# A change to a kernel

A Trainium2 kernel in Tile for eight cores. Each change is traced through the code before it is run; then its result is given, and at the end why.

## The inputs

From the reference program:

~~~python
kernel_name = 'mk_xattn_ffn_d1_seqx_r4_8b2873'
~~~

The reference program's inputs, by name, type and shape, before any split over the cores:

~~~text
x: bfloat16 [32, 128, 256]
ctx_768: bfloat16 [32, 128, 192]
L0_xattn_Wq: bfloat16 [256, 256]
L0_xattn_bq: bfloat16 [256]
L0_xattn_Wk: bfloat16 [192, 256]
L0_xattn_bk: bfloat16 [256]
L0_xattn_Wv: bfloat16 [192, 256]
L0_xattn_bv: bfloat16 [256]
L0_xattn_Wo: bfloat16 [256, 256]
L0_xattn_bo: bfloat16 [256]
L0_ffn_clip_x: bfloat16 [1]
L0_ffn_clip_down: bfloat16 [1]
L0_ffn_w_gate: bfloat16 [704, 256]
L0_ffn_w_up: bfloat16 [704, 256]
L0_ffn_w_down: bfloat16 [256, 704]
~~~

## The kernel

This version passes the check below. Lines that stand in the diff are not repeated here, as marked.

~~~python
import numpy as np
import concourse.tile as tile
from concourse import bass, mybir
F32 = mybir.dt.float32
BF16 = mybir.dt.bfloat16
I8 = mybir.dt.int8
# ... lines 7 to 303 stand in the diff
                eng.dma_start(out=out[4 * r : 4 * r + 4].rearrange("b q c -> q b c"), in_=every[:, r, :, :])
~~~

## The check

Each version is built for the chip and then run in the instruction-level simulator with its race detector on. The run must end, and the outputs must be finite and agree with the reference within bounds. A version can fail by a data race, a semaphore race, a deadlock, NaN or inf, wrong values, a read of memory that it has not written, or a refusal by the build. The simulator fills memory that was never written with NaN and refuses most reads of bytes that still belong to an earlier tile. Tile gives a tile its slot at its first write; tiles of one tag take their slots in the order in which the code first writes them, while other ready work may be reordered; a deadlock over slots is found when the kernel is built.

## Change 1, to the kernel above

~~~diff
--- before.py
+++ after.py
@@ -7,297 +7,503 @@
 AF = mybir.ActivationFunctionType
 OP = mybir.AluOpType
 AX = mybir.AxisListType
+ET = mybir.EngineType
 GROUPS = [list(range(8))]
 B, T, C, CK, H, D, I = 4, 128, 256, 192, 16, 16, 704
 NT = B * T
+IR = I // 8
+HR = C // 8
+ITILES = [(t, 128) for t in range(5)] + [(5, 64)]
 MAGIC = 12582912.0
 EPS = 1e-5
-ITILES = [(t, 128) for t in range(5)] + [(5, 64)]
 def input_shard_spec():
     ax = ("core_a", "core_b", "hbm")
-    return {"x": (ax, None, None), "ctx_768": (ax, None, None)}
+    return {
+        "x": (ax, None, None),
+        "ctx_768": (ax, None, None),
+        "L0_ffn_w_gate": (ax, None),
+        "L0_ffn_w_up": (ax, None),
+        "L0_ffn_w_down": (ax, None),
+    }
 def kernel(tc, ins, outs):
     nc = tc.nc
     out = outs[0]
     from contextlib import ExitStack
-    es = ExitStack()
-    with es:
+    V, A, P, PE = nc.vector, nc.scalar, nc.gpsimd, nc.tensor
+    with ExitStack() as es:
         cst = es.enter_context(tc.sbuf_pool(name="cst", bufs=1))
         sb = es.enter_context(tc.sbuf_pool(name="sb", bufs=1))
         wk = es.enter_context(tc.sbuf_pool(name="wk", bufs=3))
-        xt = cst.tile([128, B, C], BF16, name="xt")
-        ct = cst.tile([128, B, CK], BF16, name="ct")
+        es.enter_context(tc.manual_schedule(engines={ET.PE, ET.Activation, ET.DVE, ET.Pool, ET.SP}))
+        xt = [cst.tile([128, 2, C], BF16, name=f"xt{h}") for h in range(2)]
+        ct = [cst.tile([128, 2, CK], BF16, name=f"ct{h}") for h in range(2)]
         wq = cst.tile([128, 2, C], BF16, name="wq")
-        wk_a = cst.tile([128, C], BF16, name="wk_a")
-        wk_b = cst.tile([64, C], BF16, name="wk_b")
-        wv_a = cst.tile([128, C], BF16, name="wv_a")
-        wv_b = cst.tile([64, C], BF16, name="wv_b")
+        bq = cst.tile([1, C], BF16, name="bq")
+        wk_ = cst.tile([97, 2, C], BF16, name="wk_")
+        wv_ = cst.tile([97, 2, C], BF16, name="wv_")
         wo = cst.tile([128, 2, C], BF16, name="wo")
-        bo_bc = cst.tile([128, C], BF16, name="bo_bc")
-        bcol = cst.tile([128, 3, 2], BF16, name="bcol")
+        bo = cst.tile([1, C], BF16, name="bo")
         clips = cst.tile([1, 2], BF16, name="clips")
-        wg = cst.tile([128, 6, C], BF16, name="wg")
-        wu = cst.tile([128, 6, C], BF16, name="wu")
-        wd = cst.tile([128, 2, I], BF16, name="wd")
-        nc.sync.dma_start(out=xt[:], in_=ins["x"].rearrange("b q c -> q b c"))
-        nc.scalar.dma_start(out=ct[:], in_=ins["ctx_768"].rearrange("b q c -> q b c"))
+        wgu = cst.tile([IR, 2, C], BF16, name="wgu")
+        wd = cst.tile([HR, I], BF16, name="wd")
+        A.dma_start(out=ct[0][:], in_=ins["ctx_768"][0:2].rearrange("b q c -> q b c"))
+        nc.sync.dma_start(out=xt[0][:], in_=ins["x"][0:2].rearrange("b q c -> q b c"))
+        A.dma_start(out=wk_[0:96, :, :], in_=ins["L0_xattn_Wk"].rearrange("(t p) n -> p t n", p=96))
+        nc.sync.dma_start(out=wk_[96:97, 1, :], in_=ins["L0_xattn_bk"][None, :])
         nc.sync.dma_start(out=wq[:], in_=ins["L0_xattn_Wq"].rearrange("(t p) n -> p t n", p=128))
-        nc.scalar.dma_start(out=wk_a[:], in_=ins["L0_xattn_Wk"][0:128, :])
-        nc.sync.dma_start(out=wk_b[:], in_=ins["L0_xattn_Wk"][128:192, :])
-        for j, n in enumerate(("bq", "bk", "bv")):
-            nc.gpsimd.dma_start(out=bcol[:, j, :], in_=ins["L0_xattn_" + n].rearrange("(t p) -> p t", p=128))
-        nc.sync.dma_start(out=wv_a[:], in_=ins["L0_xattn_Wv"][0:128, :])
-        nc.sync.dma_start(out=wv_b[:], in_=ins["L0_xattn_Wv"][128:192, :])
+        nc.sync.dma_start(out=bq[:], in_=ins["L0_xattn_bq"][None, :])
+        nc.sync.dma_start(out=wv_[0:96, :, :], in_=ins["L0_xattn_Wv"].rearrange("(t p) n -> p t n", p=96))
+        nc.sync.dma_start(out=wv_[96:97, 1, :], in_=ins["L0_xattn_bv"][None, :])
+        nc.sync.dma_start(out=ct[1][:], in_=ins["ctx_768"][2:4].rearrange("b q c -> q b c"))
+        nc.sync.dma_start(out=xt[1][:], in_=ins["x"][2:4].rearrange("b q c -> q b c"))
         nc.sync.dma_start(out=wo[:], in_=ins["L0_xattn_Wo"].rearrange("(t p) n -> p t n", p=128))
-        nc.sync.dma_start(out=bo_bc[:], in_=ins["L0_xattn_bo"][:].partition_broadcast(128))
-        nc.sync.dma_start(out=clips[:, 0:1], in_=ins["L0_ffn_clip_x"][None, :])
-        nc.sync.dma_start(out=clips[:, 1:2], in_=ins["L0_ffn_clip_down"][None, :])
-        for w, n in ((wg, "gate"), (wu, "up")):
-            nc.sync.dma_start(out=w[:, 0:5, :], in_=ins["L0_ffn_w_" + n][0:640, :].rearrange("(t p) c -> p t c", p=128))
-            nc.sync.dma_start(out=w[0:64, 5, :], in_=ins["L0_ffn_w_" + n][640:704, :])
-        nc.sync.dma_start(out=wd[:], in_=ins["L0_ffn_w_down"].rearrange("(t p) i -> p t i", p=128))
+        nc.sync.dma_start(out=bo[:], in_=ins["L0_xattn_bo"][None, :])
+        A.preload_act_table_set("natural_log_exp_and_others")
         ident = cst.tile([128, 128], BF16, name="ident")
         identf = cst.tile([128, 128], F32, name="identf")
         mask = cst.tile([128, 2], F32, name="mask")
-        ones_row = cst.tile([1, 128], F32, name="ones_row")
+        warm = cst.tile([128, 512], BF16, name="warm")
         eps_t = cst.tile([128, 1], F32, name="eps_t")
-        mk = np.zeros((128, 2), np.float32)
-        mk[:, 0] = (np.arange(128) % 32) < 16
-        mk[:, 1] = 1 - mk[:, 0]
-        nc.sync.dma_start(out=mask[:], in_=nc.inline_tensor(mk, name="headmask")[:])
-        nc.sync.dma_start(out=identf[:], in_=nc.inline_tensor(np.eye(128, dtype=np.float32), name="eye")[:])
-        nc.vector.tensor_copy(ident[:], identf[:])
-        nc.vector.memset(ones_row[:], 1.0)
-        nc.vector.memset(eps_t[:], EPS)
-        ksc = cst.tile([1, 2], F32, name="ksc")
-        nc.scalar.activation(ksc[:], clips[:], AF.Exp, scale=-1.0)
-        nc.vector.tensor_scalar(ksc[:], ksc[:], 127.0, 127.0, OP.mult, OP.add)
-        nc.vector.reciprocal(ksc[:], ksc[:])
-        qb = cst.tile([128, 2], F32, name="qb")
-        kb = cst.tile([128, 2, 2], F32, name="kb")
-        vb = cst.tile([128, 2], F32, name="vb")
-        nc.vector.tensor_scalar(qb[:], bcol[:, 0, :], 0.25, None, OP.mult)
-        for par in range(2):
-            nc.vector.tensor_scalar(kb[:, :, par], bcol[:, 1, :], mask[:, par : par + 1], None, OP.mult)
-        nc.vector.tensor_copy(vb[:], bcol[:, 2, :])
-        def rstd_of(rs, mv):
-            nc.scalar.activation(rs, mv, AF.Ln, bias=eps_t[:])
-            nc.scalar.activation(rs, rs, AF.Exp, scale=-0.5)
+        ones_b = cst.tile([1, 256], BF16, name="ones_b")
+        cT = sb.tile([97, 2, NT], BF16, name="cT")
+        Va = sb.tile([128, B, H, D + 1], BF16, name="Va")
+        P.memset(ident[:], 0.0)
+        P.affine_select(ident[:], ident[:], [[-1, 128]], OP.not_equal, 1.0, 0, 1)
+        V.memset(warm[:], 0.0)
+        V.memset(cT[96:97, :, :], 1.0)
+        V.memset(eps_t[:], EPS)
+        V.memset(ones_b[:], 1.0)
+        V.tensor_reduce(
+            mask[:], ident[:].rearrange("p (g a e) -> p a g e", g=4, a=2), AX.XY, OP.add
+        )
+        P.memset(Va[:, :, :, D : D + 1], 1.0)
+        P.dma_start(out=wgu[:, 0, :], in_=ins["L0_ffn_w_gate"][:, :])
+        P.dma_start(out=wgu[:, 1, :], in_=ins["L0_ffn_w_up"][:, :])
+        P.dma_start(out=wd[:], in_=ins["L0_ffn_w_down"][:, :])
+        P.dma_start(out=clips[:, 0:1], in_=ins["L0_ffn_clip_x"][None, :])
+        P.dma_start(out=clips[:, 1:2], in_=ins["L0_ffn_clip_down"][None, :])
+        P.tensor_copy(identf[:], ident[:])
         xn = sb.tile([128, B, C], BF16, name="xn")
         xnT = sb.tile([128, 2, NT], BF16, name="xnT")
-        cT_a = sb.tile([128, NT], BF16, name="cT_a")
-        cT_b = sb.tile([64, NT], BF16, name="cT_b")
         QT = sb.tile([128, 2, NT], BF16, name="QT")
         Km = sb.tile([128, 2, 2, NT], BF16, name="Km")
-        Va = sb.tile([128, B, H, D + 1], BF16, name="Va")
-        nc.gpsimd.memset(Va[:, :, :, D : D + 1], 1.0)
         st1 = sb.tile([128, B, 6], F32, name="st1")
         mv1 = sb.tile([128, B, 2], F32, name="mv1")
         rs1 = sb.tile([128, B], F32, name="rs1")
-        for b in range(B):
-            nc.vector.bn_stats(st1[:, b, :], xt[:, b, :])
-            nc.vector.bn_aggr(mv1[:, b, :], st1[:, b, :])
-        rstd_of(rs1[:], mv1[:, :, 1])
-        for b in range(B):
-            nc.vector.tensor_scalar(xn[:, b, :], xt[:, b, :], mv1[:, b, 0:1], rs1[:, b : b + 1], OP.subtract, OP.mult)
-        with tc.psum_pool(name="ps0", bufs=1) as ps0:
-            cps = ps0.tile([128, 2, NT], BF16, name="cps")
-            for b in range(B):
-                nc.tensor.transpose(cps[:, 0, b * T : (b + 1) * T], ct[:, b, 0:128], ident[:])
-                nc.tensor.transpose(cps[0:64, 1, b * T : (b + 1) * T], ct[:, b, 128:192], ident[:])
-            nc.vector.tensor_copy(cT_a[:], cps[:, 0, :])
-            nc.vector.tensor_copy(cT_b[:], cps[0:64, 1, :])
-            xps = ps0.tile([128, 2, NT], BF16, name="xps")
-            for b in range(B):
-                for t in range(2):
-                    nc.tensor.transpose(xps[:, t, b * T : (b + 1) * T], xn[:, b, t * 128 : (t + 1) * 128], ident[:])
-            nc.vector.tensor_copy(xnT[:], xps[:])
-            for t in range(2):
-                kp = ps0.tile([128, NT], F32, name="kp", bufs=2)
-                cs = slice(t * 128, (t + 1) * 128)
-                nc.tensor.matmul(kp[:], lhsT=wk_a[:, cs], rhs=cT_a[:], start=True, stop=False)
-                nc.tensor.matmul(kp[:], lhsT=wk_b[:, cs], rhs=cT_b[:], start=False, stop=True)
-                for par in range(2):
-                    nc.scalar.activation(Km[:, t, par, :], kp[:], AF.Identity, bias=kb[:, t, par : par + 1], scale=mask[:, par : par + 1])
-            for t in range(2):
-                qp = ps0.tile([128, NT], F32, name="qp", bufs=2)
-                cs = slice(t * 128, (t + 1) * 128)
-                for kt in range(2):
-                    nc.tensor.matmul(qp[:], lhsT=wq[:, kt, cs], rhs=xnT[:, kt, :], start=kt == 0, stop=kt == 1)
-                nc.scalar.activation(QT[:, t, :], qp[:], AF.Identity, bias=qb[:, t : t + 1], scale=0.25)
-            for g in range(2):
-                vp = ps0.tile([128, 2, C], F32, name="vp", bufs=2)
-                for bb in range(2):
-                    b = 2 * g + bb
-                    ts = slice(b * T, (b + 1) * T)
-                    nc.tensor.matmul(vp[:, bb, :], lhsT=cT_a[:, ts], rhs=wv_a[:], start=True, stop=False)
-                    nc.tensor.matmul(vp[:, bb, :], lhsT=cT_b[:, ts], rhs=wv_b[:], start=False, stop=True)
-                nc.vector.tensor_copy(
-                    Va[:, 2 * g : 2 * g + 2, :, 0:D], vp[:].rearrange("p b (h d) -> p b h d", d=D)
-                )
-        wgq = sb.tile([128, 6, C], BF16, name="wgq")
-        wuq = sb.tile([128, 6, C], BF16, name="wuq")
-        wdq = sb.tile([128, 2, I], BF16, name="wdq")
-        am_w = sb.tile([128, 14], F32, name="am_w")
-        inv_w = sb.tile([128, 14], F32, name="inv_w")
-        sc_w = sb.tile([128, 14], F32, name="sc_w")
-        nc.vector.memset(am_w[:], 1.0)
-        for w, o in ((wg, 0), (wu, 6)):
-            nc.vector.tensor_reduce(am_w[:, o : o + 5], w[:, 0:5, :], AX.X, OP.max, apply_absolute_value=True)
-            nc.vector.tensor_reduce(am_w[0:64, o + 5 : o + 6], w[0:64, 5, :], AX.X, OP.max, apply_absolute_value=True)
-        nc.vector.tensor_reduce(am_w[:, 12:14], wd[:], AX.X, OP.max, apply_absolute_value=True)
-        nc.vector.tensor_scalar(sc_w[:], am_w[:], 1.0 / 127.0, None, OP.mult)
-        nc.vector.reciprocal(inv_w[:], sc_w[:])
-        for w, q, o, tl in (
-            (wg, wgq, 0, [(t, n, C) for t, n in ITILES]),
-            (wu, wuq, 6, [(t, n, C) for t, n in ITILES]),
-            (wd, wdq, 12, [(0, 128, I), (1, 128, I)]),
-        ):
-            for t, n, f in tl:
-                tmp = wk.tile([128, I], F32, name="wtmp")
-                nc.gpsimd.tensor_scalar(tmp[0:n, 0:f], w[0:n, t, :], inv_w[0:n, o + t : o + t + 1], MAGIC, OP.mult, OP.add)
-                s2 = 1.0 if o < 12 else sc_w[0:n, o + t : o + t + 1]
-                nc.gpsimd.tensor_scalar(q[0:n, t, :], tmp[0:n, 0:f], -MAGIC, s2, OP.add, OP.mult)
-        wgT = sb.tile([128, 2, I], BF16, name="wgT")
-        wuT = sb.tile([128, 2, I], BF16, name="wuT")
-        wdT = sb.tile([128, 6, C], BF16, name="wdT")
-        def transpose_weights(pool):
-            for q, qT in ((wgq, wgT), (wuq, wuT)):
-                for ct2 in range(2):
-                    p = pool.tile([128, I], BF16, name="wps")
-                    for t, n in ITILES:
-                        nc.tensor.transpose(p[:, t * 128 : t * 128 + n], q[0:n, t, ct2 * 128 : (ct2 + 1) * 128], ident[0:n, 0:n])
-                    nc.scalar.copy(qT[:, ct2, :], p[:])
-            for t, n in ITILES:
-                p = pool.tile([128, C], BF16, name="wps")
-                for ht in range(2):
-                    nc.tensor.transpose(p[0:n, ht * 128 : (ht + 1) * 128], wdq[:, ht, t * 128 : t * 128 + n], ident[:])
-                nc.scalar.copy(wdT[0:n, t, :], p[0:n, :])
+        nb1 = sb.tile([128, B], F32, name="nb1")
+        def rstd_of(rs, mv):
+            A.activation(rs, mv, AF.Ln, bias=eps_t[:])
+            A.activation(rs, rs, AF.Exp, scale=-0.5)
         x1 = sb.tile([128, B, C], F32, name="x1")
         xn2 = sb.tile([128, B, C], F32, name="xn2")
-        amx = sb.tile([128, B], F32, name="amx")
+        amx = sb.tile([128, B + 1], F32, name="amx")
+        wdq = sb.tile([HR, I], BF16, name="wdq")
+        msg = sb.tile([128, 4, IR], BF16, name="msg")
+        msgd = sb.tile([128, 6, HR], BF16, name="msgd")
+        ev = sb.tile([128, 4, 8, IR], BF16, name="ev")
+        evd = sb.tile([128, 8, 6, HR], BF16, name="evd")
+        P.memset(msgd[:], 0.0)
+        krow = cst.tile([1, 2, 128], F32, name="krow")
         with tc.psum_pool(name="psA", bufs=1) as psA:
-            for b in range(B):
-                ts = slice(b * T, (b + 1) * T)
-                O = psA.tile([128, H, D + 1], F32, name="O", tag="misc", bufs=2)
-                for r in range(4):
-                    rs_ = slice(32 * r, 32 * r + 32)
-                    S = psA.tile([128, 4, T], F32, name="S", bufs=3)
-                    for t in range(2):
-                        nc.tensor.matmul(S[:, 2 * t : 2 * t + 2, :], lhsT=QT[rs_, t, ts], rhs=Km[rs_, t, :, ts], start=True, stop=True)
-                    m = wk.tile([128, 4], BF16, name="m", bufs=4)
-                    nc.vector.tensor_reduce(m[:], S[:], AX.X, OP.max, negate=True)
-                    ST = psA.tile([128, 4, T], F32, name="ST", bufs=3)
-                    for t in range(2):
-                        for par in range(2):
-                            nc.tensor.matmul(
-                                ST[:, 2 * t + par, :], lhsT=Km[rs_, t, par, ts], rhs=QT[rs_, t, ts],
-                                start=(t + par == 0), stop=False, skip_group_check=True,
-                            )
-                    for j in range(4):
-                        nc.tensor.matmul(
-                            ST[:, j, :], lhsT=m[:, j : j + 1].to_broadcast([128, 128]), rhs=ident[:],
-                            start=False, stop=True, skip_group_check=True,
-                        )
-                    PT = wk.tile([128, 4, T], BF16, name="PT", bufs=4)
-                    nc.scalar.activation(PT[:], ST[:], AF.Exp)
-                    for j in range(4):
-                        h = 8 * (j // 2) + 2 * r + (j % 2)
-                        nc.tensor.matmul(O[:, h, :], lhsT=PT[:, j, :], rhs=Va[:, b, h, :], start=True, stop=True)
+            def ps(shape, dt, name, tag, bufs):
+                return psA.tile(shape, dt, name=name, tag=tag, bufs=bufs)
+            misc = lambda shape, dt, name: ps(shape, dt, name, "misc", 3)
+            def warm_up(n, tag="ST", bufs=2):
+                w = ps([128, 512], F32, "warmp", tag, bufs)
+                for _ in range(n):
+                    PE.matmul(w[:], lhsT=warm[:, 0:128], rhs=warm[:], start=True, stop=True)
+            def ctx_T(h):
+                p = misc([96, 2, 2 * T], BF16, "cps")
+                for bb in range(2):
+                    for kt in range(2):
+                        PE.transpose(p[:, kt, bb * T : (bb + 1) * T], ct[h][:, bb, kt * 96 : (kt + 1) * 96], ident[:])
+                A.copy(cT[0:96, :, h * 256 : (h + 1) * 256], p[:])
+            def k_mm(h):
+                p = misc([128, 2, 2 * T], F32, "kps")
+                hs = slice(h * 256, (h + 1) * 256)
+                for t in range(2):
+                    cs = slice(t * 128, (t + 1) * 128)
+                    PE.matmul(p[:, t, :], lhsT=wk_[0:96, 0, cs], rhs=cT[0:96, 0, hs], start=True, stop=False)
+                    PE.matmul(p[:, t, :], lhsT=wk_[:, 1, cs], rhs=cT[:, 1, hs], start=False, stop=True)
+                return p
+            def k_evac(h, p, t, par, act):
+                o = Km[:, t, par, h * 256 : (h + 1) * 256]
+                if act:
+                    A.activation(o, p[:, t, :], AF.Copy, scale=mask[:, par : par + 1])
+                else:
+                    V.tensor_scalar(o, p[:, t, :], mask[:, par : par + 1], None, OP.mult)
+            def v_mm(h):
+                p = misc([128, 2, C], F32, "vps")
+                for bb in range(2):
+                    ts = slice((2 * h + bb) * T, (2 * h + bb + 1) * T)
+                    PE.matmul(p[:, bb, :], lhsT=cT[0:96, 0, ts], rhs=wv_[0:96, 0, :], start=True, stop=False)
+                    PE.matmul(p[:, bb, :], lhsT=cT[:, 1, ts], rhs=wv_[:, 1, :], start=False, stop=True)
+                A.copy(Va[:, 2 * h : 2 * h + 2, :, 0:D], p[:].rearrange("p b (h d) -> p b h d", d=D))
+            def ln1_stats(h, bb):
+                V.bn_stats(st1[:, 2 * h + bb, :], xt[h][:, bb, :])
+                V.bn_aggr(mv1[:, 2 * h + bb, :], st1[:, 2 * h + bb, :])
+            def ln1_rstd(h):
+                rstd_of(rs1[:, 2 * h : 2 * h + 2], mv1[:, 2 * h : 2 * h + 2, 1])
+            def x_T(h):
+                p = misc([128, 2, 2 * T], BF16, "xps")
+                for bb in range(2):
+                    for kt in range(2):
+                        PE.transpose(p[:, kt, bb * T : (bb + 1) * T], xn[:, 2 * h + bb, kt * 128 : (kt + 1) * 128], ident[:])
+                return p
+            def q_mm(h):
+                p = misc([128, 2, 2 * T], F32, "qps")
+                hs = slice(h * 256, (h + 1) * 256)
+                for t in range(2):
+                    cs = slice(t * 128, (t + 1) * 128)
+                    PE.matmul(p[:, t, :], lhsT=bq[:, cs], rhs=ones_b[:], start=True, stop=False)
+                    for kt in range(2):
+                        PE.matmul(p[:, t, :], lhsT=wq[:, kt, cs], rhs=xnT[:, kt, hs], start=False, stop=kt == 1)
+                return p
+            def q_evac(h, p, t, act):
+                o = QT[:, t, h * 256 : (h + 1) * 256]
+                if act:
+                    A.mul(o, p[:, t, :], 0.25)
+                else:
+                    V.tensor_scalar(o, p[:, t, :], 0.25, None, OP.mult)
+            U = {}
+            def S_mm(u):
+                b, r = divmod(u, 4)
+                ts, rs_ = slice(b * T, (b + 1) * T), slice(32 * r, 32 * r + 32)
+                S = ps([128, 4, T], F32, "S", "S", 3)
+                for t in range(2):
+                    PE.matmul(S[:, 2 * t : 2 * t + 2, :], lhsT=QT[rs_, t, ts], rhs=Km[rs_, t, :, ts], start=True, stop=True)
+                U[u] = {"S": S}
+            def S_max(u):
+                m = wk.tile([128, 4], BF16, name="m", bufs=4)
+                V.tensor_reduce(m[:], U[u]["S"][:], AX.X, OP.max, negate=True)
+                U[u]["m"] = m
+            def ST_mm(u):
+                b, r = divmod(u, 4)
+                ts, rs_ = slice(b * T, (b + 1) * T), slice(32 * r, 32 * r + 32)
+                ST = ps([128, 4, T], F32, "ST", "ST", 2)
+                for j in range(4):
+                    PE.matmul(
+                        ST[:, j, :], lhsT=Km[rs_, j // 2, j % 2, ts], rhs=QT[rs_, j // 2, ts],
+                        start=j == 0, stop=False, skip_group_check=True,
+                    )
+                U[u]["ST"] = ST
+            def m_mm(u):
+                ST, m = U[u]["ST"], U[u]["m"]
+                for j in range(4):
+                    PE.matmul(
+                        ST[:, j, :], lhsT=m[:, j : j + 1].to_broadcast([128, 128]), rhs=ident[:],
+                        start=False, stop=True, skip_group_check=True,
+                    )
+            def exp(u):
+                PT = wk.tile([128, 4, T], BF16, name="PT", bufs=4)
+                A.activation(PT[:], U[u]["ST"][:], AF.Exp)
+                U[u]["PT"] = PT
+            O, X = {}, {}
+            def PV(u):
+                b, r = divmod(u, 4)
+                if r == 0:
+                    O[b] = misc([128, H, D + 1], F32, "O")
+                for j in range(4):
+                    h = 8 * (j // 2) + 2 * r + (j % 2)
+                    PE.matmul(O[b][:, h, :], lhsT=U[u]["PT"][:, j, :], rhs=Va[:, b, h, :], start=True, stop=True)
+            def c1(b):
                 rec = wk.tile([128, H, 1], F32, name="rec")
-                nc.vector.reciprocal(rec[:], O[:, :, D : D + 1])
                 On = wk.tile([128, H, D], BF16, name="On")
-                nc.vector.tensor_tensor(On[:], O[:, :, 0:D], rec[:].to_broadcast([128, H, D]), OP.mult)
-                oT_ps = psA.tile([128, 2, T], BF16, name="oT_ps", tag="misc", bufs=2)
+                V.reciprocal(rec[:], O[b][:, :, D : D + 1])
+                V.tensor_tensor(On[:], O[b][:, :, 0:D], rec[:].to_broadcast([128, H, D]), OP.mult)
+                X[b] = {"On": On}
+            def c2(b):
+                p = misc([128, 2, T], BF16, "oT_ps")
+                oT = wk.tile([128, 2, T], BF16, name="oT")
+                On = X[b]["On"][:].rearrange("p h d -> p (h d)")
                 for t in range(2):
-                    nc.tensor.transpose(oT_ps[:, t, :], On[:].rearrange("p h d -> p (h d)")[:, t * 128 : (t + 1) * 128], ident[:])
-                oT = wk.tile([128, 2, T], BF16, name="oT")
+                    PE.transpose(p[:, t, :], On[:, t * 128 : (t + 1) * 128], ident[:])
+                A.copy(oT[:], p[:])
+                X[b]["oT"] = oT
+            def c3a(b):
+                xp = misc([128, C], F32, "xp")
+                PE.matmul(xp[:], lhsT=ident[:], rhs=xt[b // 2][:, b % 2, :], start=True, stop=False)
+                PE.matmul(xp[:], lhsT=ones_b[:, 0:128], rhs=bo[:], start=False, stop=False)
+                X[b]["xp"] = xp
+            def c3b(b):
                 for t in range(2):
-                    nc.scalar.activation(oT[:, t, :], oT_ps[:, t, :], AF.Identity, bias=vb[:, t : t + 1])
-                xp = psA.tile([128, C], F32, name="xp", tag="misc", bufs=2)
-                nc.tensor.matmul(xp[:], lhsT=ident[:], rhs=xt[:, b, :], start=True, stop=False)
-                nc.tensor.matmul(xp[:], lhsT=ident[:], rhs=bo_bc[:], start=False, stop=False)
-                for t in range(2):
-                    nc.tensor.matmul(xp[:], lhsT=oT[:, t, :], rhs=wo[:, t, :], start=False, stop=t == 1)
+                    PE.matmul(X[b]["xp"][:], lhsT=X[b]["oT"][:, t, :], rhs=wo[:, t, :], start=False, stop=t == 1)
+            def c4_stats(b):
                 st2 = wk.tile([128, 6], F32, name="st2")
                 mv2 = wk.tile([128, 2], F32, name="mv2")
+                V.bn_stats(st2[:], X[b]["xp"][:])
+                V.bn_aggr(mv2[:], st2[:])
+                X[b]["mv"] = mv2
+            def c4_copy(b):
+                A.copy(x1[:, b, :], X[b]["xp"][:])
+            def c4_rstd(b):
                 rs2 = wk.tile([128, 1], F32, name="rs2")
+                rstd_of(rs2[:], X[b]["mv"][:, 1:2])
+                X[b]["rs"] = rs2
+            def c4_nb(b):
                 nb2 = wk.tile([128, 1], F32, name="nb2")
-                nc.vector.bn_stats(st2[:], xp[:])
-                nc.vector.bn_aggr(mv2[:], st2[:])
-                rstd_of(rs2[:], mv2[:, 1:2])
-                nc.vector.tensor_scalar(nb2[:], mv2[:, 0:1], -1.0, rs2[:], OP.mult, OP.mult)
-                nc.scalar.activation(xn2[:, b, :], xp[:], AF.Identity, bias=nb2[:], scale=rs2[:])
-                nc.scalar.copy(x1[:, b, :], xp[:])
-                nc.vector.tensor_reduce(amx[:, b : b + 1], xn2[:, b, :], AX.X, OP.max, apply_absolute_value=True)
-        def global_scale(pool, am, k, nm):
+                V.tensor_scalar(nb2[:], X[b]["mv"][:, 0:1], -1.0, X[b]["rs"][:], OP.mult, OP.mult)
+                X[b]["nb"] = nb2
+            def c4_xn2(b):
+                P.tensor_scalar(xn2[:, b, :], x1[:, b, :], X[b]["rs"][:], X[b]["nb"][:], OP.mult, OP.add)
+            def c4_max(b):
+                V.tensor_reduce(amx[:, b : b + 1], xn2[:, b, :], AX.X, OP.max, apply_absolute_value=True)
+            W = {}
+            def w_absmax_gu():
+                am = wk.tile([IR, 2], F32, name="am_gu", bufs=1)
+                sc = wk.tile([IR, 2], F32, name="sc_gu", bufs=1)
+                inv = wk.tile([IR, 2], F32, name="inv_gu", bufs=1)
+                V.tensor_reduce(am[:], wgu[:], AX.X, OP.max, apply_absolute_value=True)
+                V.tensor_scalar(sc[:], am[:], 1.0 / 127.0, None, OP.mult)
+                V.reciprocal(inv[:], sc[:])
+                W["gu"] = (sc, inv)
+            def w_absmax_d():
+                sc = wk.tile([HR, 1], F32, name="sc_d", bufs=1)
+                inv = wk.tile([HR, 1], F32, name="inv_d", bufs=1)
+                V.tensor_reduce(sc[:], wd[:], AX.X, OP.max, apply_absolute_value=True)
+                V.tensor_scalar(sc[:], sc[:], 1.0 / 127.0, None, OP.mult)
+                V.reciprocal(inv[:], sc[:])
+                W["d"] = (sc, inv)
+            gq = sb.tile([IR, 2, C], BF16, name="gq")
+            def w_quant():
+                sc, inv = W["gu"]
+                for g in range(2):
+                    tmp = wk.tile([IR, C], F32, name="tmp_gu", bufs=2)
+                    P.tensor_scalar(tmp[:], wgu[:, g, :], inv[:, g : g + 1], MAGIC, OP.mult, OP.add)
+                    P.tensor_scalar(gq[:, g, :], tmp[:], -MAGIC, sc[:, g : g + 1], OP.add, OP.mult)
+                sc, inv = W["d"]
+                tmp = wk.tile([HR, I], F32, name="tmp_d", bufs=1)
+                P.tensor_scalar(tmp[:], wd[:], inv[:], MAGIC, OP.mult, OP.add)
+                P.tensor_scalar(wdq[:], tmp[:], -MAGIC, sc[:], OP.add, OP.mult)
+            def w_T():
+                p = misc([128, 4, IR], BF16, "wps")
+                for g in range(2):
+                    for kt in range(2):
+                        PE.transpose(p[:, 2 * g + kt, :], gq[:, g, kt * 128 : (kt + 1) * 128], ident[0:IR, 0:IR])
+                A.copy(msg[:], p[:])
+                p = misc([128, 6, HR], BF16, "wpd")
+                for t, n in ITILES:
+                    PE.transpose(p[0:n, t, :], wdq[:, t * 128 : t * 128 + n], ident[0:HR, 0:HR])
+                A.copy(msgd[:, 0:5, :], p[:, 0:5, :])
+                A.copy(msgd[0:64, 5, :], p[0:64, 5, :])
+            def w_send():
+                with tc.collective(replica_groups=GROUPS, shared_outs=[ev[:], evd[:]], sems=2) as cc:
+                    r0, r1 = cc.sems
+                    inc = cc.remote_dma_broadcast_einops(ev[:], msg[:], remote_sem=r0, repeat="R p g f -> S p g R f")
+                    incd = cc.remote_dma_broadcast_einops(evd[:], msgd[:], remote_sem=r1, repeat="R p t f -> S p R t f")
+                    cc.wait_inc(r0, inc, acquire=[ev[:]])
+                    cc.wait_inc(r1, incd, acquire=[evd[:]])
+            warm_up(6)
+            ctx_T(0)
+            ln1_stats(0, 0)
+            ln1_stats(0, 1)
+            ln1_rstd(0)
+            kp = k_mm(0)
+            k_evac(0, kp, 0, 0, True)
+            k_evac(0, kp, 0, 1, True)
+            for bb in range(2):
+                V.tensor_scalar(xn[:, bb, :], xt[0][:, bb, :], mv1[:, bb, 0:1], rs1[:, bb : bb + 1], OP.subtract, OP.mult)
+            k_evac(0, kp, 1, 0, False)
+            k_evac(0, kp, 1, 1, False)
+            xp_ = x_T(0)
+            V.tensor_copy(xnT[:, :, 0:256], xp_[:])
+            v_mm(0)
+            qp = q_mm(0)
+            q_evac(0, qp, 0, True)
+            q_evac(0, qp, 1, False)
+            S_mm(0)
+            S_mm(1)
+            ST_mm(0)
+            S_max(0)
+            def early(u):
+                if u == 1:
+                    ln1_stats(1, 0)
+                if u == 2:
+                    ln1_stats(1, 1)
+                b, k = divmod(u - 5, 4)
+                if u >= 5 and k == 0 and b < 3:
+                    c1(b)
+                b, k = divmod(u - 8, 4)
+                if u >= 8 and b < 3 and k == 0:
+                    c4_stats(b)
+                    c4_copy(b)
+                if u >= 8 and b < 3 and k == 1:
+                    c4_nb(b)
+                    c4_xn2(b)
+                if u >= 8 and b < 3 and k == 3:
+                    c4_max(b)
+            def late(u):
+                if u == 0:
+                    ctx_T(1)
+                if u == 1:
+                    W["kp"] = k_mm(1)
+                    k_evac(1, W["kp"], 0, 0, True)
+                if u == 2:
+                    ln1_rstd(1)
+                    k_evac(1, W["kp"], 0, 1, True)
+                    V.tensor_scalar(
+                        nb1[:, 2:4], mv1[:, 2:4, 0], -1.0, None, OP.mult
+                    )
+                    V.tensor_tensor(nb1[:, 2:4], nb1[:, 2:4], rs1[:, 2:4], OP.mult)
+                    for b in (2, 3):
+                        P.tensor_scalar(xn[:, b, :], xt[1][:, b - 2, :], rs1[:, b : b + 1], nb1[:, b : b + 1], OP.mult, OP.add)
+                if u == 3:
+                    k_evac(1, W["kp"], 1, 0, True)
+                    k_evac(1, W["kp"], 1, 1, True)
+                    v_mm(1)
+                if u == 4:
+                    p = x_T(1)
+                    A.copy(xnT[:, :, 256:512], p[:])
+                if u == 5:
+                    p = q_mm(1)
+                    q_evac(1, p, 0, True)
+                    q_evac(1, p, 1, True)
+                if u == 6:
+                    w_absmax_gu()
+                if u == 7:
+                    w_absmax_d()
+                    w_quant()
+                if u == 13:
+                    w_T()
+                    w_send()
+                b, k = divmod(u - 6, 4)
+                if u >= 6 and b < 3:
+                    if k == 0:
+                        c2(b)
+                    if k == 1:
+                        c3a(b)
+                        c3b(b)
+                    if k == 2:
+                        c4_rstd(b)
+            for u in range(16):
+                early(u)
+                if u + 1 < 16:
+                    S_max(u + 1)
+                m_mm(u)
+                exp(u)
+                if u + 2 < 16:
+                    S_mm(u + 2)
+                if u + 1 < 16:
+                    ST_mm(u + 1)
+                if u >= 1:
+                    PV(u - 1)
+                late(u)
+            kinv = cst.tile([1, 2], F32, name="kinv")
+            A.activation(kinv[:], clips[:], AF.Exp, scale=-1.0)
+            V.tensor_scalar(kinv[:], kinv[:], 127.0, 127.0, OP.mult, OP.add)
+            V.reciprocal(kinv[:], kinv[:])
+            V.tensor_copy(krow[:], kinv[:].unsqueeze(2).to_broadcast([1, 2, 128]))
+            b = 3
+            X[3] = {}
+            c3a(b)
+            PV(15)
+            xp3 = X[3]["xp"]
+            c1(b)
+            X[3]["xp"] = xp3
+            c2(b)
+            c3b(b)
+            c4_stats(b)
+            mm = wk.tile([128, 2], F32, name="mm", bufs=1)
+            c4_rstd(b)
+            V.tensor_reduce(mm[:, 0:1], X[b]["xp"][:], AX.X, OP.max)
+            V.tensor_reduce(mm[:, 1:2], X[b]["xp"][:], AX.X, OP.min)
+            c4_nb(b)
+            V.tensor_scalar(amx[:, 3:5], mm[:], X[b]["rs"][:], X[b]["nb"][:], OP.mult, OP.add)
+            A.activation(xn2[:, b, :], X[b]["xp"][:], AF.Identity, bias=X[b]["nb"][:], scale=X[b]["rs"][:])
+            c4_copy(b)
+        def max_send(pool, am, nm):
             mine = cst.tile([1, 1], F32, name="mine" + nm)
             every = cst.tile([1, 8], F32, name="every" + nm)
             a1 = cst.tile([128, 1], F32, name="a1" + nm)
-            nc.vector.tensor_reduce(a1[:], am, AX.X, OP.max)
+            V.tensor_reduce(a1[:], am, AX.X, OP.max, apply_absolute_value=True)
             p1 = pool.tile([1, 128], F32, name="p1")
-            nc.tensor.transpose(p1[:], a1[:], identf[:])
-            nc.vector.tensor_reduce(mine[:], p1[:], AX.X, OP.max)
-            nc.vector.tensor_scalar(mine[:], mine[:], k, None, OP.mult)
+            PE.transpose(p1[:], a1[:], identf[:])
+            V.tensor_reduce(mine[:], p1[:], AX.X, OP.max)
             with tc.collective(replica_groups=GROUPS, shared_outs=[every[:]], sems=1) as cc:
                 (recv,) = cc.sems
                 inc = cc.remote_dma_broadcast_einops(every[:], mine[:], remote_sem=recv, repeat="R p f -> S p (R f)")
                 cc.wait_inc(recv, inc, acquire=[every[:]])
+            return every
+        def max_scale(pool, every, k, nm):
             p2 = pool.tile([128, 8], F32, name="p2")
-            nc.tensor.matmul(p2[:], lhsT=ones_row[:], rhs=every[:], start=True, stop=True)
+            PE.matmul(p2[:], lhsT=k, rhs=every[:], start=True, stop=True)
             s = cst.tile([128, 1], F32, name="s" + nm)
             inv = cst.tile([128, 1], F32, name="inv" + nm)
-            nc.vector.tensor_reduce(s[:], p2[:], AX.X, OP.max)
-            nc.vector.reciprocal(inv[:], s[:])
+            V.tensor_reduce(s[:], p2[:], AX.X, OP.max)
+            V.reciprocal(inv[:], s[:])
             return s, inv
         xq = sb.tile([128, 2, NT], BF16, name="xq")
         xq8 = sb.tile([128, 2, NT], I8, name="xq8")
+        xTs = sb.tile([128, 2, NT], F32, name="xTs")
+        hT = sb.tile([128, 6, NT], BF16, name="hT")
+        amh = sb.tile([128, 2, 6], F32, name="amh")
         with tc.psum_pool(name="psB", bufs=1) as psB:
-            transpose_weights(psB)
+            everyx = max_send(psB, amx[:], "x")
+            A.preload_act_table(AF.Silu)
             xT = psB.tile([128, 2, NT], F32, name="xT")
-            for t in range(2):
-                for b in range(B):
-                    nc.tensor.transpose(xT[:, t, b * T : (b + 1) * T], xn2[:, b, t * 128 : (t + 1) * 128], identf[:])
-            sx, invx = global_scale(psB, amx[:], ksc[:, 0:1], "x")
-            nc.scalar.activation(xq8[:, 0, :], xT[:, 0, :], AF.Copy, scale=invx[:])
-            nc.vector.tensor_scalar(xq8[:, 1, :], xT[:, 1, :], invx[:], None, OP.mult)
-            nc.scalar.copy(xq[:, 0, :], xq8[:, 0, :])
-            nc.vector.tensor_copy(xq[:, 1, :], xq8[:, 1, :])
-        asc = sb.tile([128, 12], F32, name="asc")
-        nc.vector.tensor_scalar(asc[:], sc_w[:, 0:12], sx[:], None, OP.mult)
-        hT = sb.tile([128, 6, NT], F32, name="hT")
-        amh = sb.tile([128, 6], F32, name="amh")
-        nc.vector.memset(amh[:], 0.0)
+            for half in range(2):
+                hs = slice(half * 256, (half + 1) * 256)
+                for b in (2 * half, 2 * half + 1):
+                    for t in range(2):
+                        PE.transpose(xT[:, t, b * T : (b + 1) * T], xn2[:, b, t * 128 : (t + 1) * 128], identf[:])
+                if half == 0:
+                    V.tensor_copy(xTs[:, :, hs], xT[:, :, hs])
+                else:
+                    A.copy(xTs[:, :, hs], xT[:, :, hs])
+            warmB = psB.tile([128, 512], F32, name="warmB")
+            for _ in range(8):
+                PE.matmul(warmB[:], lhsT=warm[:, 0:128], rhs=warm[:], start=True, stop=True)
+            sx, invx = max_scale(psB, everyx, krow[:, 0, :], "x")
+            V.tensor_scalar(xq8[:, :, 0:256], xTs[:, :, 0:256], invx[:], None, OP.mult)
+            V.tensor_copy(xq[:, :, 0:256], xq8[:, :, 0:256])
+            A.activation(xq8[:, :, 256:512], xTs[:, :, 256:512], AF.Copy, scale=invx[:])
+            A.copy(xq[:, :, 256:512], xq8[:, :, 256:512])
+        V.memset(amh[:], 0.0)
+        V.memset(hT[64:128, 5, :], 0.0)
+        hmin = wk.tile([128, NT], BF16, name="hmin", bufs=1)
         with tc.psum_pool(name="psC", bufs=3) as psC:
             for t, n in ITILES:
                 G = psC.tile([128, NT], F32, name="G")
-                U = psC.tile([128, NT], F32, name="U")
+                Up = psC.tile([128, NT], F32, name="Up")
                 isl = slice(t * 128, t * 128 + n)
-                for wT, P in ((wgT, G), (wuT, U)):
-                    for kt in range(2):
-                        nc.tensor.matmul(P[0:n, :], lhsT=wT[:, kt, isl], rhs=xq[:, kt, :], start=kt == 0, stop=kt == 1)
+                for g, Pt in ((0, G), (1, Up)):
+                    for hs in (slice(0, 256), slice(256, 512)) if t == 0 else (slice(0, 512),):
+                        for kt in range(2):
+                            PE.matmul(
+                                Pt[0:n, hs], lhsT=ev[:, 2 * g + kt, :, :].rearrange("p r f -> p (r f)")[:, isl],
+                                rhs=xq[:, kt, hs], start=kt == 0, stop=kt == 1,
+                            )
                 sg = wk.tile([128, NT], F32, name="sg")
-                nc.scalar.activation(sg[0:n, :], G[0:n, :], AF.Silu, scale=asc[0:n, t : t + 1])
-                nc.vector.scalar_tensor_tensor(hT[0:n, t, :], U[0:n, :], asc[0:n, 6 + t : 7 + t], sg[0:n, :], OP.mult, OP.mult)
-                nc.vector.tensor_reduce(amh[0:n, t : t + 1], hT[0:n, t, :], AX.X, OP.max, apply_absolute_value=True)
+                A.activation(sg[0:n, :], G[0:n, :], AF.Silu, scale=sx[0:n, :])
+                V.tensor_tensor_reduce(
+                    hT[0:n, t, :], Up[0:n, :], sg[0:n, :], sx[0:n, :], -3.0e38, OP.mult, OP.max, accum_out=amh[0:n, 0, t : t + 1]
+                )
+                V.tensor_scalar(hmin[0:n, :], hT[0:n, t, :], 1.0, None, OP.mult, OP.min, accum_out=amh[0:n, 1, t : t + 1])
         ot = sb.tile([128, B, C], BF16, name="ot")
         every = sb.tile([128, 8, B, C], BF16, name="every")
         hq8 = sb.tile([128, 6, NT], I8, name="hq8")
         hq = sb.tile([128, 6, NT], BF16, name="hq")
         with tc.psum_pool(name="psD", bufs=1) as psD:
-            sh, invh = global_scale(psD, amh[:], ksc[:, 1:2], "h")
+            everyh = max_send(psD, amh[:].rearrange("p a t -> p (a t)"), "h")
+            warmD = psD.tile([128, 512], F32, name="warmD")
+            for _ in range(10):
+                PE.matmul(warmD[:], lhsT=warm[:, 0:128], rhs=warm[:], start=True, stop=True)
+            sh, invh = max_scale(psD, everyh, krow[:, 1, :], "h")
+            yps = []
             for b in range(B):
                 ts = slice(b * T, (b + 1) * T)
-                for n, tsl in ((128, slice(0, 5)), (64, slice(5, 6))):
-                    nc.vector.tensor_scalar(hq8[0:n, tsl, ts], hT[0:n, tsl, ts], invh[0:n, :], None, OP.mult)
-                    nc.scalar.copy(hq[0:n, tsl, ts], hq8[0:n, tsl, ts])
-                yp = psD.tile([128, C], F32, name="yp", bufs=2)
+                V.tensor_scalar(hq8[:, :, ts], hT[:, :, ts], invh[:], None, OP.mult)
+                A.copy(hq[:, :, ts], hq8[:, :, ts])
+                yp = psD.tile([128, C], F32, name="yp", bufs=3)
                 for t, n in ITILES:
-                    nc.tensor.matmul(yp[:], lhsT=hq[0:n, t, ts], rhs=wdT[0:n, t, :], start=t == 0, stop=t == 5)
-                nc.vector.scalar_tensor_tensor(ot[:, b, :], yp[:], sh[:], x1[:, b, :], OP.mult, OP.add)
+                    PE.matmul(yp[:], lhsT=hq[0:n, t, ts], rhs=evd[0:n, :, t, :], start=t == 0, stop=t == 5)
+                yps.append(yp)
+                if b >= 1:
+                    V.scalar_tensor_tensor(ot[:, b - 1, :], yps[b - 1][:], sh[:], x1[:, b - 1, :], OP.mult, OP.add)
+            V.scalar_tensor_tensor(ot[:, 3, :], yps[3][:], sh[:], x1[:, 3, :], OP.mult, OP.add)
             with tc.collective(replica_groups=GROUPS, shared_outs=[every[:]], sems=1) as cc:
                 (recv,) = cc.sems
-                inc = cc.remote_dma_broadcast_einops(every[:], ot[:], remote_sem=recv, repeat="R p b c -> S p R b c".replace("S p R b c", "S p R b c"))
+                inc = cc.remote_dma_broadcast_einops(every[:], ot[:], remote_sem=recv, repeat="R p b c -> S p R b c")
                 cc.wait_inc(recv, inc, acquire=[every[:]])
             for r in range(8):
                 eng = nc.sync if r % 2 == 0 else nc.scalar
~~~

### Trace

1. The diff in order.
   - `input_shard_spec` shards gate, up and down weights: 704/8 = 88 rows (`IR`) and 256/8 = 32 rows (`HR`) per core.
   - `manual_schedule` fixes the order on five engines. Input tiles are split into halves `xt[h]` and `ct[h]`, and `wk_`/`wv_` become 97 rows with the bias in row 96.
   - Constants are built on chip: `ident`, `mask`, `ones_b`, `warm`, and row 96 of `cT`.
   - The `psA` phase becomes staged functions, with tags `misc` 3, `S` 3 and `ST` 2. The stages are driven by `early(u)` and `late(u)` over `for u in range(16)`, followed by a tail for `b = 3`.
   - Weight shards are quantised, transposed into `msg`/`msgd` and broadcast into `ev`/`evd` with two semaphores.
   - `global_scale` splits into `max_send` and `max_scale`. `amx` grows to `[128, B + 1]`, and `amh` holds a max and a min.
   - The final phases read `ev`, `evd`, `xTs`, `x1` and `everyh`.

2. Constants and biases. Is the mask right?
   - `ident` is viewed as `p (g a e) -> p a g e` with g=4, a=2, e=16 and summed over g and e. Row p gives 1 in column a = (p // 16) % 2, which is the removed `headmask`.
   - For the K bias, `wk_[96:97, 1, :]` holds `bk`, and `V.memset(cT[96:97, :, :], 1.0)` supplies the ones.
   - The first matmul uses `wk_[0:96, 0, cs]` and the second all 97 rows of half 1, so the unwritten `wk_[96, 0, :]` is never read. The same holds for V.
   - Q takes `bq` by a one-row matmul with `start=True`. This closes.

3. PSUM space. `S`, `ST` and `misc` need 3+2+3 = 8 banks. The largest tiles are 512 fp32 = 2 KiB, among them `kps` [2, 256], `vps` [2, 256] and `S` [4, 128]. The Trainium skill's PSUM page gives 8 banks of 2 KiB per partition, so `psA` fits exactly. `psC` takes 2 tags x 3 = 6 banks. `psD` takes p1, warmD, p2 and three `yp` = 6 banks. `psB` holds p1, p2, warmB and xT (two banks) = 5.

4. Can the fixed order deadlock on `S` and `ST`?
   - Before the loop come `S_mm(0)`, `S_mm(1)`, `ST_mm(0)` and `S_max(0)`.
   - Trip 0 runs S_max(1), m_mm(0), exp(0), S_mm(2) and ST_mm(1). ST then holds units 0 and 1.
   - Trip 1 runs exp(1) and then ST_mm(2), which needs exp(0), already earlier on the scalar queue. S_mm(3) needs S_max(0), also earlier. No later instruction is required.

5. Can `misc` deadlock?
   - O[0] is first written in trip 1 by PV(0) and last read by c1(0) in early(5). `kps` of half 1 lives from late(1) to late(3). In trip 3 `vps` takes the third slot, and in trip 4 `xps` takes a slot freed by `kps` or `vps`.
   - O[1] starts in trip 5, after c1(0), and ends at early(9). Between them `qps` (trip 5), `oT_ps` (6) and `xp` (7) have two other slots, and each is read by work placed soon after.
   - Trip 13: c1(2) frees O[2], PV(12) opens O[3], and `wps` and `wpd` use the other two slots.
   - Tail: `xp` of 3 opens beside O[3], and `oT_ps` follows c1(3). Slots come from the free pool, so no cycle shows.

6. Data order for the second half. S_mm(8) runs in trip 6 and reads QT and Km columns 256 up. These come from late(5) `q_evac` and late(1) to late(3) `k_evac`. PV(8), in trip 9, reads `Va` written in late(3). Both precede their readers.

7. Weight exchange.
   - `gq` is quantised in late(7) and transposed in late(13). `msg[:, 2g+kt, :]` is 88 wide, and `ev` viewed as `p (r f)` gives column r*88+f, the global intermediate index used by `isl`.
   - `msgd` is [128, 6, 32]. `evd[0:n, :, t, :]` gives 8*32 = 256 output columns in rank order.
   - Rows 64 to 127 of tile 5 are zeroed by `P.memset(msgd[:], 0.0)`, so the send reads nothing unwritten.
   - Each wait uses its own semaphore, `r0` or `r1`.

8. Which trips run the post-attention stages for each batch?
   - `c1`, from `divmod(u - 5, 4)` with k=0: u = 5, 9, 13 for b = 0, 1, 2.
   - `c2` and `c3`, from `divmod(u - 6, 4)`: u = 6, 10, 14, then u = 7, 11, 15.
   - `c4_rstd`, with k=2: u = 8, 12, 16.
   - `c4_stats` and `c4_copy`, from `divmod(u - 8, 4)` with k=0: u = 8, 12, 16. `c4_nb` and `c4_xn2`: u = 9, 13, 17. `c4_max`: u = 11, 15, 19.

9. Does the loop reach those values? It is `for u in range(16)`, so the last u is 15. At u = 15, `early` computes divmod(7, 4) = (1, 3) and runs `c4_max(1)`. `late` computes divmod(9, 4) = (2, 1) and runs `c3a(2)` and `c3b(2)`. Trips 16, 17 and 19 do not occur, so every c4 stage for b = 2 is missing unless the tail supplies it.

10. Does the tail supply it? After the loop the lines are the `kinv` computation, then `b = 3`, `c3a(b)`, `PV(15)`, `c1(b)`, `c2(b)`, `c3b(b)`, `c4_stats(b)`, `c4_rstd(b)`, the `mm` reductions, `c4_nb(b)`, the `amx[:, 3:5]` write, the `xn2[:, b, :]` activation and `c4_copy(b)`. All have b = 3. No printed line calls a c4 function with 2.

11. Who writes `x1[:, 2, :]`, `xn2[:, 2, :]` and `amx[:, 2:3]`?
    - The writers are `c4_copy`, `c4_xn2` and `c4_max`, plus the tail's b = 3 writes. `amx` gets columns 0 and 1 from the loop and 3 and 4 from the tail. There is no memset of `amx`, `xn2` or `x1`. All three are named single-buffer tiles in `sb`, so no earlier tile supplies values.
    - The readers are certain: `max_send(psB, amx[:], "x")` reduces all five columns; the xT loop transposes `xn2[:, b, ...]` for b in (2, 3) when half = 1; the output line reads `x1[:, b - 1, :]` with b = 3.

12. Remaining places. `hT[64:128, 5, :]` is zeroed before `hq8` reads all rows. `krow` is written before `psB`. `amh` is zeroed before its partial-row writes. No fault closes there that would come ahead of step 11.

13. Weighing. The unwritten batch-2 column is met on every core and every schedule, first by the vector reduction over `amx[:]`. NaN would then spread through `x1[:, 2, :]` to batch 2's output, so a NaN report is the close alternative label. The cause is a read of memory never written. No build refusal or cycle was found ahead of it. The forecast is failure by an unwritten read.

Verdict before the run: it reads memory that it has not written, or goes out of bounds (chance of passing: 4 in 100).

### Result

The version read memory that it had not written, or went out of bounds.

~~~text
concourse.bass_interp.WorkerFailure: Worker process crashed during simulation: 1 (exit code 1), 2 (exit code 1), 3 (exit code 1), 4 (exit code 1), 5 (exit code 1), 6 (exit code 1), 7 (exit code 1), 8 (exit code 1)
Worker 1 raised RuntimeError: Attempt to read data for sbuf tensor amx_165 (id: 37) accessed memory that's partially uninitialized
(The other workers' errors are in this exception's `raised`, and on stderr.)
~~~

## Trying a fix

Steps 8 to 11 of the trace found this fault. The message's `amx` is the tile that `max_send` reduces whole; its column 2 has no writer, because `range(16)` stops before trips 16, 17 and 19. `xn2[:, 2, :]` and `x1[:, 2, :]` lack writers too, so the repair supplies all c4 stages.

~~~diff
--- before.py
+++ after.py
@@ -389,4 +389,9 @@
                     PV(u - 1)
                 late(u)
+            c4_stats(2)
+            c4_copy(2)
+            c4_rstd(2)
+            c4_nb(2)
+            c4_xn2(2)
             kinv = cst.tile([1, 2], F32, name="kinv")
             A.activation(kinv[:], clips[:], AF.Exp, scale=-1.0)
@@ -409,4 +414,5 @@
             V.tensor_reduce(mm[:, 1:2], X[b]["xp"][:], AX.X, OP.min)
             c4_nb(b)
+            c4_max(2)
             V.tensor_scalar(amx[:, 3:5], mm[:], X[b]["rs"][:], X[b]["nb"][:], OP.mult, OP.add)
             A.activation(xn2[:, b, :], X[b]["xp"][:], AF.Identity, bias=X[b]["nb"][:], scale=X[b]["rs"][:])
~~~

All five `amx` columns and all four batches of `xn2` and `x1` now have writers before their readers. No tile or bank is added in total. In the tail `O[3]`, `xp` of 2 and `xp` of 3 fill `misc`, but the new reads of `xp` 2 precede `c2(3)`, so no cycle arises. The remaining risk is a fault in the later phases that the first failure hid: the partial `hT` rows, the value bounds or the exchanges. That weighs little. Chance of passing: 87 in 100.

The patched version passed the check.

The run confirms that the build, the simulator's checks and the output bounds all pass; the patched version was not run on a chip. The patch cures the fault and takes nothing of the change back. Batch 2's c4 stages are issued after the loop, and `c4_max(2)` stands among the tail's lines for batch 3. "No tile or bank is added" is inexact: the calls make `st2`, `mv2`, `rs2` and `nb2` once more, under existing tags.

## Why change 1 failed

The rule that decides the case is that a read by a vector instruction, such as the reduction over `amx[:]`, needs a write before it. It comes from the check's description and the message.

Before the change, one body under `for b in range(B)` computed `xn2`, `x1` and the maximum for each batch in turn. Every batch reached its own writes, with no trip offset to count.

A chip would be harmed too (not run): `xn2` and `x1` of batch 2 are never computed, yet both feed the output.

The trace in hindsight. The forecast before the first run was right. Steps 8 to 11 decided it: the trip table, the tail without b = 2, and the readers of column 2.

Step 7 agrees with the code on `msgd`: `P.memset(msgd[:], 0.0)` zeroes all of it, and the later copies leave the zeros only in rows 64 to 127 of tile 5.

Step 13's "NaN would then spread" was not borne out by a run; the simulator stopped at the read. That result settles that the build finished, so the conclusions of steps 4 and 5, that no slot deadlock arises, hold for it. The patched version's pass shows that no second fault was hidden in the later phases that the check could find.

To carry over. When the stages of a loop are shifted by guards, such as `divmod(u - offset, 4)` here, compute the trip of each stage for every batch that the guards admit, the last one (here 2) above all. Compare it with the loop's end, and check that whatever falls outside is issued after the loop.
